# A change to a kernel

A Trainium2 kernel in raw Bass. Each change is traced through the code before it is run; then its result is given, and at the end why.

## The inputs

The reference program's inputs, by name, type and shape:

~~~text
x: float32 [2, 1024, 256]
ctx_768: float32 [2, 77, 192]
L0_attn_Wq: float32 [256, 256]
L0_attn_Wk: float32 [256, 256]
L0_attn_Wv: float32 [256, 256]
L0_attn_Wo: float32 [256, 256]
L0_attn_last_k_init: float32 [63, 16, 16]
L0_attn_last_v_init: float32 [63, 16, 16]
L0_xattn_w_q: float32 [256, 1024]
L0_xattn_w_k: float32 [192, 1024]
L0_xattn_w_v: float32 [192, 1024]
L0_xattn_w_out: float32 [1024, 256]
L0_xattn_b_out: float32 [256]
L0_ffn_shared_w1: float32 [256, 1024]
L0_ffn_shared_b1: float32 [1024]
L0_ffn_shared_w2: float32 [1024, 256]
L0_ffn_shared_b2: float32 [256]
L0_ffn_router_w: float32 [256, 8]
L0_ffn_router_b: float32 [8]
L0_ffn_exp_w1: float32 [8, 256, 1024]
L0_ffn_exp_b1: float32 [8, 1024]
L0_ffn_exp_w2: float32 [8, 1024, 256]
L0_ffn_exp_b2: float32 [8, 256]
~~~

## The kernel

This version passes the check below. Parts that the changes do not touch are left out, as marked.

~~~python
import numpy as np
import concourse.bass as bass
from concourse import mybir
from concourse.alu_op_type import AluOpType as ALU
ACT = mybir.ActivationFunctionType
AX = mybir.AxisListType
F32 = mybir.dt.float32
F32R = mybir.dt.float32r
BF16 = mybir.dt.bfloat16
I32 = mybir.dt.int32
U32 = mybir.dt.uint32
P = 128
EPS = 1e-5
MASKED = -1e30
CREDIT = 64
class Region:
    def __init__(self, nc, start, end):
        self.nc, self.at, self.end = nc, start, end
    def place(self, name, shape, dtype):
        size = int(np.prod(shape[1:])) * (2 if dtype == BF16 else 4)
        t = self.nc.alloc_sbuf_tensor_at(name, shape, dtype, offset=self.at)
        self.at += (size + 63) // 64 * 64
        assert self.at <= self.end, (name, self.at, self.end)
        return t
def sweep(eng, base, pairs, body, stages=3, beside=()):
    lag = stages // 2 * 2
    for k in range(lag):
        body(base + k, k % 2, [n <= k for n in range(stages)])
        if k < len(beside):
            beside[k]()
    with eng.Fori(lag // 2, pairs) as j:
        body(base + j * 2, 0, [True] * stages)
        body(base + j * 2 + 1, 1, [True] * stages)
    for k in range(stages - 1):
        body(base + pairs * 2 + k, k % 2, [n > k for n in range(stages)])
def decoder_layer(nc, x, ctx, wq, wk, wv, wo, last_k, last_v, xq, xk, xv, xo, xb,
                  sw1, sb1, sw2, sb2, rw, rb, ew1, eb1, ew2, eb2, out):
    B, L, D = x.shape
    TOK = B * L
    NT = TOK // P
    TB = L // P
    W1, H, DH = last_k.shape
    W = W1 + 1
    DC = D // P
    CK, CD = ctx.shape[1:]
    XA = xq.shape[1]
    XH = 16
    XD = XA // XH
    HP = XA // P
    FL = XH * CK
    FC = -(-FL // P)
    FLAST = FL - (FC - 1) * P
    E, _, FF = ew1.shape
    KF = FF // P
    BLOCKS = (2 * TOK) // P + E
    HROW = 32
    HG = H * HROW // P
    KW = P + W
    b1_rows = nc.dram_tensor("b1_rows", [3, E + 1, FF], BF16, kind="Internal").ap()
    b2_rows = nc.dram_tensor("b2_rows", [3, E + 2, D], BF16, kind="Internal").ap()
    slot_x = nc.dram_tensor("slot_x", [BLOCKS * P, D], F32, kind="Internal").ap()
    slot_y = nc.dram_tensor("slot_y", [BLOCKS * P, D], F32, kind="Internal").ap()
    xf = x.rearrange("b l d -> (b l) d").rearrange("(t p) d -> p t d", p=P)
    of = out.rearrange("b l d -> (b l) d").rearrange("(t p) d -> p t d", p=P)
# ... lines 65 to 67 left out
    X = keep.place("X", [P, NT, D], F32)
    ident = keep.place("ident", [P, P], F32)
    identb = keep.place("identb", [P, P], BF16)
    window = keep.place("window", [P, 2 * KW], BF16)
    ones = keep.place("ones", [P, P], F32)
    onesb = keep.place("onesb", [P, P], BF16)
    before = keep.place("before", [P, P], F32)
    rw_sb = keep.place("rw_sb", [P, DC, E], F32)
    rb_sb = keep.place("rb_sb", [1, E], F32)
# ... lines 77 to 84 left out
    PLACES = 3
    WN = 2 * KF * D
# ... lines 87 to 106 left out
    xn = reg.place("xn", [P, D], F32)
# ... lines 108 to 114 left out
    V = [reg.place(f"V{i}", [P, H, HROW], F32) for i in range(2)]
# ... lines 116 to 127 left out
    KB = reg.place("KB", [P, B, HP, 2 * CK], F32)
# ... lines 129 to 133 left out
    VZ = P + 2 * CK + P
    VB = reg.place("VB", [P, HP, B, VZ], F32)
# ... lines 136 to 147 left out
    XN3 = reg.place("XN3", [P, NT, D], F32)
    r3c = reg.at
    logits = reg.place("logits", [P, NT, E], F32)
    XN3c = reg.place("XN3c", [P, D], F32)
    xn2 = reg.place("xn2", [P, D], F32)
    xt2h = reg.place("xt2h", [P, DC, P], F32R)
    xt2l = reg.place("xt2l", [P, DC, P], F32R)
    negm2 = reg.place("negm2", [P, XH], F32)
    den2 = reg.place("den2", [P, 2, XH], F32)
    prob2 = [reg.place(f"prob2_{i}", [P, XH, CK], F32) for i in range(2)]
    pth = reg.place("pth", [P, FC, P], F32R)
    ptl = reg.place("ptl", [P, FC, P], F32R)
    x3t = reg.place("x3t", [P, DC, P], F32)
    stats2 = reg.place("stats2", [P, 16], F32)
    stats3 = reg.place("stats3", [P, 16], F32)
# ... lines 163 to 191 left out
    PQ = [nc.alloc_psum_tensor(f"PQ{i}", [P, 2, 512], F32) for i in range(4)]
    RT_SHIFTED, RT_SEL = 2, 10
# ... lines 194 to 197 left out
    def sem(name):
        sems[name] = nc.alloc_semaphore(name)
        return sems[name]
    def split_product(pe, o, left, right, start, stop):
        (lh, ll), (rh, rl) = left, right
        pe.matmul(o, lh, rh, start=start, stop=False)
        pe.matmul(o, lh, rl, start=False, stop=False)
        return pe.matmul(o, ll, rh, start=False, stop=stop)
    passed = sem("passed")
    def pass_waits(eng):
        eng.sem_inc(passed, 1)
    ld = {n: sem("ld_" + n) for n in ("x", "w4", "ctx", "last", "lastv", "xq", "xk", "xv", "xo", "bias",
                                      "small", "brow", "b1r")}
# ... lines 211 to 225 left out
    c_names = ("ln", "xn", "xT", "xh", "xl", "S", "max", "sub", "exp", "sum", "rd", "nrm", "pT", "ph", "pl", "o",
# ... lines 227 to 238 left out
    C = CREDIT
    block_ctx = nc.Block()
    block = block_ctx.__enter__()
    CH_WT, CH_WO, CH_CT, CH_KI, CH_WQ, CH_K, CH_V, CH_A, CH_VW = 0, 2, 3, 4, 5, 7, 9, 11, 19
    CHUNKS = 25
    HALF = FL // 2
    VW_CH = [(b, n) for b in range(B) for n in range(0, FC, 4)]
    def vw_rows(n):
        return P if n < FC - 1 else FLAST
    @block.sync
    def _(sp):
# ... lines 250 to 295 left out
        with sp.Fori(0, BLOCKS) as t:
            sp.dma_start(slot_tiles[bass.ds(t, 1)].rearrange("t p d -> p (t d)"), zeros[:, :]).then_inc(zeroed, 16)
        slot_out = slot_y.rearrange("(t p) d -> t p d", p=P)
        with sp.Fori(2 * NT, BLOCKS) as t:
            sp.dma_start(slot_out[bass.ds(t, 1)].rearrange("t p d -> p (t d)"), zeros[:, :]).then_inc(zeroed, 16)
        def raw_weights(e):
            sp.wait_ge(w_split, 2 * (e + 1))
            sp.dma_start(raw[:, 0:DC * FF].rearrange("p (c f) -> p c f", c=DC),
                         ew1[e].rearrange("(c p) f -> p c f", p=P)).then_inc(ld_raw, 16)
            sp.dma_start(raw[:, DC * FF:].rearrange("p (c n) -> p c n", c=KF),
                         ew2[e].rearrange("(c p) n -> p c n", p=P)).then_inc(ld_raw, 16)
        raw_weights(0)
        sp.wait_ge(c["lgc"], C + NT)
        sp.dma_start(b2r[:, :], b2_rows.rearrange("r e f -> r (e f)")).then_inc(ld["b1r"], 16)
        def load_shared(i, par):
            sp.wait_ge(f["xT"], C + i - 1)
            sp.dma_start(xf_sb[par][:, :], XN3[:, bass.ds(i, 1), :].rearrange("p t d -> p (t d)")).then_inc(f_x[par], 16)
        sp.wait_ge(c["x3c"], C + NT)
        with sp.Fori(0, NT // 2) as j:
            load_shared(j * 2, 0)
# ... lines 316 to 320 left out
        def slots(i, par, on):
            if on[0]:
                sp.wait_ge(f["xT"], C + i - 1)
                sp.dma_start(xf_sb[par][:, :], slot_tiles[bass.ds(i - NT, 1)].rearrange("t p d -> p (t d)")).then_inc(f_x[par], 16)
            if on[2]:
                sp.wait_ge(f["y"], C + i - 1)
                sp.dma_start(slot_out[bass.ds(i - 2 - NT, 1)].rearrange("t p d -> p (t d)"), y_sb[par][:, :]).then_inc(f_st[par], 16)
        sweep(sp, NT, pairs, slots)
        sp.wait_ge(g_done, 16 * NT)
    @block.gpsimd
    def _(pool):
# ... lines 332 to 334 left out
        def did(ins):
            nonlocal steps
            steps += 1
            ins.then_inc(made_steps, 1)
# ... lines 339 to 375 left out
        def step(ins):
            nonlocal bias_steps
            bias_steps += 1
            ins.then_inc(p_steps, 1)
            pool.wait_ge(p_steps, bias_steps)
# ... lines 381 to 395 left out
        pool.wait_ge(made, 3)
        def inverse_deviation(st, s, t):
            pool.wait_ge(s, C + t * 4 + 3)
            pool.tensor_tensor(st[:, 8:9], st[:, 7:8], minus_half[:, :], ALU.pow).then_inc(s, 1)
        with pool.Fori(0, NT) as t:
            inverse_deviation(stats, a["ln"], t)
        def split_weights(g):
            if g < PLACES:
                pool.wait_ge(ld_raw, 32 * (g + 1))
            else:
                pool.wait_ge(ld_raw_pool, 32 * (g - PLACES + 1))
            high, low = wts[:, g % PLACES, 0, :], wts[:, g % PLACES, 1, :]
            pool.tensor_copy(high, raw[:, :]).then_inc(w_split, 1)
            pool.wait_ge(w_split, 2 * g + 1)
            pool.tensor_tensor(low, raw[:, :], high.bitcast(F32), ALU.subtract).then_inc(w_split, 1)
        pool.wait_ge(a["x1"], C + NT)
        pool.wait_ge(ld_raw, 32)
        def cross(i, par, on):
            if on[3]:
                inverse_deviation(stats3, c["ln3"], i - 3)
            if on[0]:
                inverse_deviation(stats2, c["ln"], i)
            if on[1]:
                t = i - 1
                pool.wait_ge(c["xn"], C + t + 1)
                xt = X[:, bass.ds(t, 1), :].rearrange("p t d -> p (t d)")
                pool.tensor_tensor(xt, xt, b_out[:, :], ALU.add).then_inc(c["bo"], 1)
                part = bass.ds(t * (WN // NT), WN // NT)
                high, low = wts[:, 0, 0, part], wts[:, 0, 1, part]
                pool.tensor_copy(high, raw[:, part]).then_inc(c["wh"], 1)
                pool.wait_ge(c["wh"], C + t + 1)
                pool.tensor_tensor(low, raw[:, part], high.bitcast(F32), ALU.subtract).then_inc(c["wl"], 1)
            if on[1]:
                pool.wait_ge(c["rd"], C + t + 1)
                pr = prob2[1 - par][:, :, :]
                pool.tensor_tensor(pr, pr, den2[:, 1, :].unsqueeze(2).broadcast_to([P, XH, CK]), ALU.mult).then_inc(c["nrm"], 1)
        sweep(pool, 0, NT // 2, cross, 4)
        pool.wait_ge(c["wl"], C + NT)
        pool.sem_inc(w_split, 2)
        pool.wait_ge(c["x2"], C + NT)
        pool.wait_ge(c["lgc"], C + NT)
        pool.iota(iota8[:, :], pattern=[[1, E]], base=0, channel_multiplier=0,
                  allow_small_or_imprecise_dtypes=True).then_inc(rt_idx, 1)
        pool.wait_ge(rt_idx, 1)
        pool.iota(iotab[:, :], pattern=[[1, BLOCKS]], base=0, channel_multiplier=0,
                  allow_small_or_imprecise_dtypes=True).then_inc(rt_idx, 1)
        pool.wait_ge(rt_idx, 2)
        split_weights(1)
        pool.wait_ge(zeroed, 16 * (2 * BLOCKS - 2 * NT))
        pool.wait_ge(rt_done, 1)
        for t in range(NT):
            for k in range(2):
                pool.indirect_dma_start(slot_x, bass.IndirectOffsetOnAxis(dest[:, k, t:t + 1], 0),
                                        XN3[:, t, :], None).then_inc(scattered, 16)
        def load_weights(g):
            pool.wait_ge(w_split, 2 * g)
            pool.dma_start(raw[:, 0:DC * FF].rearrange("p (c f) -> p c f", c=DC),
                           ew1[g - 1].rearrange("(c p) f -> p c f", p=P)).then_inc(ld_raw_pool, 16)
            pool.dma_start(raw[:, DC * FF:].rearrange("p (c n) -> p c n", c=KF),
                           ew2[g - 1].rearrange("(c p) n -> p c n", p=P)).then_inc(ld_raw_pool, 16)
# ... lines 456 to 471 left out
        for t in range(NT):
            for k, y in enumerate((ya, yb)):
                pool.indirect_dma_start(y[:, t, :], None, slot_y,
                                        bass.IndirectOffsetOnAxis(dest[:, k, t:t + 1], 0)).then_inc(g_y[t], 16)
    self_qkv, self_s, self_t = PQ[0], PQ[1], PQ[2]
    self_o = PQ[3][:, 0, :].rearrange("p (g n) -> p g n", g=HG)
    self_m = PQ[3][:, 1, :]
    BANKS = ((PQ[0][:, 0, :], 0, 6), (PQ[0][:, 1, :], 6, 12), (PQ[1][:, 0, :], 12, XH))
    cross_x = PQ[1][:, 1, 0:D]
    cross_t = (PQ[2][:, 0, :], PQ[2][:, 1, :], PQ[3][:, 0, :])
    TCH = ((0, 4), (4, 8), (8, FC))
    cross_o = PQ[3][:, 1, 0:D]
    cross_l = PQ[1][:, 0, 512 - E:512]
    cross_x3 = PQ[3][:, 0, D:2 * D]
# ... lines 486 to 489 left out
    def tile_of(t):
        return X[:, bass.ds(t, 1), :].rearrange("p t d -> p (t d)")
    def sweep_self_attention(eng, body):
        for k in range(2):
            body(k, k, [n <= k for n in range(3)] + [True])
        for b in range(B):
            with eng.Fori(b * TB // 2 + 1, (b + 1) * TB // 2 - (b + 1) // B) as j:
                body(j * 2, 0, [True] * 4)
                body(j * 2 + 1, 1, [True] * 4)
            if b + 1 < B:
                for k in range(2):
                    body((b + 1) * TB + k, k, [True] * 4, b + 1)
        for k in range(2):
            body(NT - 2 + k, k, [True] * 3 + [k == 0])
        for k in range(2):
            body(NT + k, k, [n > k for n in range(3)] + [False])
    def before_of(stack):
        places = stack[:, :, :].rearrange("p c (n w) -> p c n w", w=W)
        return places[:, :, 0:4:3, :]
    def twice(keys):
        return keys.unsqueeze(2).broadcast_to([P, keys.shape[1], 2, W])
    def unit(i, par, on, w):
        return C + (i - 1) * 8 + w, on[1] if w >= 0 else on[2], 1 - par if w >= 0 else par
    @block.tensor
    def _(pe):
        def begins(n):
            if n >= 4:
                pe.wait_ge(p_act, n - 3)
                pe.wait_ge(p_dve, n - 3)
            return PQ[n % 4]
        pe.wait_ge(made_steps, 15)
        pe.wait_ge(ld["w4"], 64)
        for ch in range(DC):
# ... lines 523 to 529 left out
        ps = begins(CH_WO)
# ... lines 531 to 536 left out
        ps = begins(CH_CT)
# ... lines 538 to 543 left out
        ps = begins(CH_KI)
# ... lines 545 to 549 left out
        for ch in range(2):
# ... lines 551 to 581 left out
        for n, (b, c0) in enumerate(VW_CH):
            ps = begins(CH_VW + n)
            for ch in range(c0, min(c0 + 4, FC)):
                M = vw_rows(ch)
# ... lines 586 to 596 left out
        def self_attention(i, par, on, starts=0):
# ... lines 598 to 612 left out
            def transposed(w):
                n, is_on, _ = unit(i, par, on, w)
                if not is_on:
                    return
                pe.wait_ge(a["exp"], n + 1)
                pe.wait_ge(a[f"ev{w % 2}"], C + (i - 1) * 4 + w // 2)
                for k in range(3):
                    last = pe.transpose(self_t[:, w % 2, k * P:(k + 1) * P], prob[w % 4][:, k * P:(k + 1) * P], ident[:, :])
                last.then_inc(a["tr"], 1)
# ... lines 622 to 694 left out
        def cross(i, par, on):
            if on[1]:
                batch = bass.ds((i - 1) // TB, 1)
                pe.wait_ge(c["xh"], C + i)
                pe.wait_ge(c["xl"], C + i)
                for k, (ps, h0, h1) in enumerate(BANKS):
                    if k == 0:
                        pe.wait_ge(c["exp"], C + (i - 2) * 2 + 1)
                    else:
                        pe.wait_ge(c["sub"], C + (i - 2) * 2 + k)
                    if k == 2:
                        pe.wait_ge(c["lgc"], C + i - 3)
                    for ch in range(DC):
                        right = [m[:, batch, ch, h0 * CK:h1 * CK].rearrange("p b n -> p (b n)") for m in (Ah, Al)]
                        last = split_product(pe, ps[:, 0:(h1 - h0) * CK], (xt2h[:, ch, :], xt2l[:, ch, :]),
                                             right, ch == 0, ch == 1)
                    last.then_inc(c["S"], 1)
            if on[0]:
                pe.wait_ge(c["xn"], C + i + 1)
                pe.wait_ge(c["xl"], C + i)
                for ch in range(DC):
                    last = pe.transpose(cross_x[:, ch * P:(ch + 1) * P], xn2[:, ch * P:(ch + 1) * P], ident[:, :])
                last.then_inc(c["xT"], 1)
            if on[3]:
                pe.wait_ge(c["xn3"], C + i - 2)
                pe.wait_ge(c["pl"], C + (i - 2) * 3)
                for ch in range(DC):
                    last = pe.transpose(cross_x3[:, ch * P:(ch + 1) * P],
                                        XN3c[:, ch * P:(ch + 1) * P], ident[:, :])
                last.then_inc(c["x3T"], 1)
            if on[2]:
                pe.wait_ge(c["nrm"], C + i - 1)
                flat = prob2[par][:, :, :].rearrange("p h k -> p (h k)")
                for k, (c0, c1) in enumerate(TCH):
                    pe.wait_ge(c["pl"], C + (i - 3) * 3 + k + 1)
                    if k == 2 and on[3]:
                        pe.wait_ge(c["x3"], C + i - 2)
                    for n in range(c0, c1):
                        M = vw_rows(n)
                        last = pe.transpose(cross_t[k][0:M, (n - c0) * P:(n - c0 + 1) * P], flat[:, n * P:n * P + M], ident[:, :])
                    last.then_inc(c["pT"], 1)
            if on[3]:
                pe.wait_ge(c["x3"], C + i - 2)
                if on[1]:
                    pe.wait_ge(c["sub"], C + i * 2)
                pe.wait_ge(c["lgc"], C + i - 3)
                pe.matmul(cross_l, ones[0:1, :], rb_sb[:, :], start=True, stop=False)
                for ch in range(DC):
                    last = pe.matmul(cross_l, x3t[:, ch, :], rw_sb[:, ch, :], start=False, stop=ch == 1)
                last.then_inc(c["lg"], 1)
            if on[2]:
                batch = bass.ds((i - 2) // TB, 1)
                pe.wait_ge(c["x2"], C + i - 2)
                for k, (c0, c1) in enumerate(TCH):
                    pe.wait_ge(c["pl"], C + (i - 2) * 3 + k + 1)
                    for n in range(c0, c1):
                        M = vw_rows(n)
                        right = [m[0:M, batch, n, :].rearrange("p b d -> p (b d)") for m in (VWh, VWl)]
                        last = split_product(pe, cross_o, (pth[0:M, n, :], ptl[0:M, n, :]), right, n == 0, n == FC - 1)
                last.then_inc(c["o"], 1)
        pe.wait_ge(ld["small"], 48)
        sweep(pe, 0, NT // 2, cross, 4)
        pe.wait_ge(rt, RT_SEL)
        pe.matmul(rank_ps, before[:, :], sel.rearrange("p t e -> p (t e)"), start=True, stop=True).then_inc(rt_pe, 1)
        pe.matmul(total_ps, ones[:, :], sel.rearrange("p t e -> p (t e)"), start=True, stop=True).then_inc(rt_pe, 1)
        def experts(routed):
            def body(i, par, on):
                def weights_of(block, rows):
                    if not routed:
                        return (lambda part, lo, n: wts[:, 0, part, lo:lo + n]), (lambda n, at: rows[0:3, at:at + n])
                    width = FF if rows is b1r else D
                    at_block = bass.ds(block - NT, 1)
                    stage = pe.value_load(stage_of[0:1, at_block], min_val=1, max_val=E)
                    place = pe.value_load(place_of[0:1, at_block], min_val=0, max_val=PLACES - 1)
                    if rows is b1r:
                        pe.wait_ge(w_split, stage * 2 + 2)
                    return (lambda part, lo, n: wts[:, bass.ds(place, 1), part, lo:lo + n].rearrange("p o n -> p (o n)"),
                            lambda n, at: rows[0:3, bass.ds(stage * width + at, n)])
                if on[1]:
                    weight, bias = weights_of(i - 1, b1r)
                    pe.wait_ge(f["xh"], C + i)
                    pe.wait_ge(f["xl"], C + i)
                    pe.wait_ge(f["act"], C + i - 2)
                    ps = up_banks[1 - par]
                    for n in range(2):
                        pe.matmul(ps[:, n, :], onesb[0:3, :], bias(512, n * 512), start=True, stop=False)
                    for ch in range(DC):
                        for part in range(2):
                            for n in range(2):
                                pe.matmul(ps[:, n, :], fxh[:, ch, :], weight(part, ch * FF + n * 512, 512), start=False, stop=False)
                        for n in range(2):
                            last = pe.matmul(ps[:, n, :], fxl[:, ch, :], weight(0, ch * FF + n * 512, 512), start=False, stop=ch == 1)
                    last.then_inc(f["up"], 1)
                if on[0]:
                    pe.wait_ge(f_x[par], (i - par) * 8 + 16)
                    pe.wait_ge(f["xl"], C + i)
                    for ch in range(DC):
                        last = pe.transpose(ffn_x[:, ch * P:(ch + 1) * P], xf_sb[par][:, ch * P:(ch + 1) * P], ident[:, :])
                    last.then_inc(f["xT"], 1)
                if on[2]:
                    weight, bias = weights_of(i - 2, b2r)
                    pe.wait_ge(f["hl"], C + (i - 1) * 2)
                    pe.wait_ge(f["y"], C + i - 2)
                    pe.matmul(down_y, onesb[0:3, :], bias(D, 0), start=True, stop=False)
                    for k in range(KF):
                        last = split_product(pe, down_y, (hth[:, k, :], htl[:, k, :]),
                                             [weight(part, DC * FF + k * D, D) for part in range(2)], False, k == KF - 1)
                    last.then_inc(f["dn"], 1)
                if on[1]:
                    pe.wait_ge(f["act"], C + i)
                    pe.wait_ge(f["hl"], C + (i - 1) * 2)
                    for n in range(2):
                        for k in range(4):
                            last = pe.transpose(down_t[:, n, k * P:(k + 1) * P], hact[:, (4 * n + k) * P:(4 * n + k + 1) * P], ident[:, :])
                        last.then_inc(f["hT"], 1)
            return body
# ... lines 811 to 817 left out
    def _(act):
        def copy(o, i, scale=1.0):
            return nc.scalar.activation(o, i, ACT.Copy, scale=scale)
# ... lines 821 to 831 left out
        for ch in range(DC):
# ... lines 833 to 840 left out
        for ch in range(2):
# ... lines 842 to 862 left out
        for n, (b, c0) in enumerate(VW_CH):
# ... lines 864 to 874 left out
        def self_attention(i, par, on, starts=0):
            keys = self_qkv[:, 0, :].rearrange("p (c n) -> p c n", c=4)
            for u in range(8):
# ... lines 878 to 904 left out
                if on[0] and u == 5:
                    act.wait_ge(a["qT"], C + i + 1)
                    copy(qe[par][0:64, :, :].rearrange("p (a c) n -> p a (c n)", a=2), self_qkv[0:64, :, :]).then_inc(a["qE"], 1)
                if on[1]:
                    n, _, _ = unit(i, par, on, u)
                    act.wait_ge(a["max"], n + 1)
                    act.wait_ge(a["tr"], n - 3)
                    if u == 0:
                        act.wait_ge(a["rd"], C + i - 2)
                    for k in range(2):
                        h = 2 * u + k
                        last = nc.scalar.activation(prob[u % 4][:, k * KW:(k + 1) * KW], self_s[:, u % 2, k * KW:(k + 1) * KW],
                                                    ACT.Exp, bias=negm[:, 1 - par, h:h + 1], accum_out=den[:, 1 - par, h:h + 1])
                    last.then_inc(a["exp"], 1)
                if on[0] and u == 7:
                    act.wait_ge(a["kT"], C + i + 1)
                    copy(kst[par][:, 0:4, W:KW], keys).then_inc(a["kA"], 1)
        sweep_self_attention(act, self_attention)
        act.wait_ge(a["x1"], C + NT)
        def cross(i, par, on):
            if on[0]:
                act.wait_ge(c["xT"], C + i + 1)
                copy(xt2h[:, :, :], cross_x.rearrange("p (c n) -> p c n", c=DC)).then_inc(c["xh"], 1)
            if on[3]:
                act.wait_ge(c["x3T"], C + i - 2)
                copy(x3t[:, :, :], cross_x3.rearrange("p (c n) -> p c n", c=DC)).then_inc(c["x3"], 1)
            if on[2]:
                for k, (c0, c1) in enumerate(TCH):
                    act.wait_ge(c["pT"], C + (i - 2) * 3 + k + 1)
                    if k < 2:
                        last = copy(pth[:, c0:c1, :], cross_t[k].rearrange("p (a n) -> p a n", a=4))
                    else:
                        copy(pth[:, c0, :], cross_t[k][:, 0:P])
                        last = copy(pth[0:FLAST, c0 + 1, :], cross_t[k][0:FLAST, P:2 * P])
                    last.then_inc(c["ph"], 1)
            if on[1]:
                act.wait_ge(c["nrm"], C + i - 2)
                act.wait_ge(c["pT"], C + (i - 2) * 3)
                act.wait_ge(c["max"], C + (i - 1) * 3 + 1)
                ps, h0, h1 = BANKS[0]
                for h in range(h0, h1):
                    last = nc.scalar.activation(prob2[1 - par][:, h, :], ps[:, h * CK:(h + 1) * CK], ACT.Exp,
                                                bias=negm2[:, h:h + 1], accum_out=den2[:, 0, h:h + 1])
                last.then_inc(c["exp"], 1)
                act.wait_ge(c["sub"], C + i * 2)
                rest = prob2[1 - par][:, h1:XH, :]
                nc.scalar.activation(rest, rest, ACT.Exp).then_inc(c["exp"], 1)
        sweep(act, 0, NT // 2, cross, 4)
        act.wait_ge(rt, RT_SHIFTED)
        nc.scalar.activation(e8[1][:, :, :], e8[0][:, :, :], ACT.Exp).then_inc(rt_act, 1)
        def experts(routed):
            def body(i, par, on):
                if on[1]:
                    act.wait_ge(f["up"], C + i)
                    act.wait_ge(f["hT"], C + (i - 1) * 2)
                    nc.scalar.activation(hact[:, :].rearrange("p (a n) -> p a n", a=2), up_banks[1 - par][:, :, :], ACT.Gelu).then_inc(f["act"], 1)
                if on[0]:
                    act.wait_ge(f["xT"], C + i + 1)
                    copy(fxh[:, :, :], ffn_x.rearrange("p (c n) -> p c n", c=DC)).then_inc(f["xh"], 1)
                if on[2] and routed:
                    act.wait_ge(f["dn"], C + i - 1)
                    act.wait_ge(f_st[par], (i - par - 2 - NT) * 8 + C)
                    copy(y_sb[par][:, :], down_y).then_inc(f["y"], 1)
                if on[1]:
                    for n in range(2):
                        act.wait_ge(f["hT"], C + (i - 1) * 2 + n + 1)
                        copy(hth[:, 4 * n:4 * n + 4, :], down_t[:, n, :].rearrange("p (a n) -> p a n", a=4)).then_inc(f["hh"], 1)
            return body
        sweep(act, 0, NT // 2, experts(False))
# ... lines 974 to 980 left out
    def _(dve):
        def less_high(o, whole, high):
            return dve.tensor_tensor(o, whole, high.bitcast(F32), ALU.subtract)
# ... lines 984 to 990 left out
        for ch in range(DC):
# ... lines 992 to 1000 left out
        for ch in range(2):
# ... lines 1002 to 1024 left out
        for n, (b, c0) in enumerate(VW_CH):
# ... lines 1026 to 1034 left out
        def layer_norm_steps(o, tile, st, s, free):
            def moments(t):
                pass_waits(dve)
                dve.bn_stats(st[:, 0:6], tile(t)).then_inc(s, 1)
            def variance(t):
                dve.wait_ge(s, C + t * 4 + 1)
                pass_waits(dve)
                dve.bn_aggr(st[:, 6:8], st[:, 0:6]).then_inc(s, 1)
                dve.wait_ge(s, C + t * 4 + 2)
                dve.tensor_scalar(st[:, 7:8], st[:, 7:8], EPS, None, ALU.add).then_inc(s, 1)
            def normalized(t):
                dve.wait_ge(s, C + t * 4 + 4)
                dve.wait_ge(free, C + t)
                return dve.tensor_scalar(o, tile(t), st[:, 6:7], st[:, 8:9], ALU.subtract, ALU.mult)
            return moments, variance, normalized
        dve.wait_ge(p_pe, CHUNKS)
        dve.wait_ge(ld["x"], 16)
        moments, variance, normalized = layer_norm_steps(xn[:, :], tile_of, stats, a["ln"], a["xT"])
# ... lines 1053 to 1062 left out
        def self_attention(i, par, on, starts=0):
            keys = self_qkv[:, 1, :].rearrange("p (c n) -> p c n", c=4)
            for u in range(8):
# ... lines 1066 to 1080 left out
                    dve.tensor_tensor(o_sb[:, :, :], self_o, o_sb[:, :, :], ALU.mult).then_inc(a["on"], 1)
# ... lines 1082 to 1102 left out
                if on[1]:
                    n, _, _ = unit(i, par, on, u)
                    dve.wait_ge(a["S"], n + 1)
                    dve.tensor_reduce(negm[:, 1 - par, 2 * u:2 * u + 2], self_s[:, u % 2, 0:2 * KW].rearrange("p (n k) -> p n k", n=2),
                                      AX.X, ALU.max, negate=True).then_inc(a["max"], 1)
                if on[2] and u == 0:
                    dve.wait_ge(a["exp"], C + (i - 1) * 8)
                    dve.wait_ge(a["rT"], C + i - 2)
                    dve.reciprocal(den[:, par, :], den[:, par, :]).then_inc(a["rc"], 1)
                    dve.wait_ge(a["rc"], C + i - 1)
                    dve.tensor_copy(rden[:, :, :], den[:, par, :].unsqueeze(2).broadcast_to([P, H, HROW])).then_inc(a["rd"], 1)
                if on[2] and u == 6:
                    dve.wait_ge(a["op"], C + i - 1)
                    xt = tile_of(i - 2)
                    dve.tensor_tensor(xt, self_m[:, 0:D], xt, ALU.add).then_inc(a["x1"], 1)
                if on[0] and u == 7:
                    dve.wait_ge(a["kT"], C + i + 1)
# ... lines 1120 to 1122 left out
        dve.wait_ge(a["x1"], C + NT)
        dve.wait_ge(ld["small"], 48)
        def cross(i, par, on):
            if on[3]:
                t = i - 3
                dve.wait_ge(c["o"], C + t + 1)
                dve.wait_ge(c["bo"], C + t + 1)
                xt = tile_of(t)
                dve.tensor_tensor(xt, cross_o, xt, ALU.add).then_inc(c["x2"], 1)
                dve.wait_ge(c["x2"], C + t + 1)
                moments3(t)
                variance3(t)
            if on[0]:
                moments(i)
                variance(i)
            if on[3]:
                normalized3(t).then_inc(c["xn3"], 1)
            if on[0]:
                normalized(i).then_inc(c["xn"], 1)
            if on[3]:
                dve.wait_ge(c["xn3"], C + t + 1)
                dve.tensor_copy(XN3[:, bass.ds(t, 1), :].rearrange("p t d -> p (t d)"), XN3c[:, :]).then_inc(c["x3c"], 1)
            if on[1]:
                dve.wait_ge(c["exp"], C + (i - 1) * 2)
                for k, (ps, h0, h1) in enumerate(BANKS):
                    dve.wait_ge(c["S"], C + (i - 1) * 3 + k + 1)
                    dve.tensor_reduce(negm2[:, h0:h1], ps[:, 0:(h1 - h0) * CK].rearrange("p (h k) -> p h k", k=CK),
                                      AX.X, ALU.max, negate=True).then_inc(c["max"], 1)
                dve.wait_ge(c["max"], C + i * 3)
                dve.wait_ge(c["pT"], C + (i - 2) * 3)
                for ps, h0, h1 in BANKS[1:]:
                    dve.tensor_tensor(prob2[1 - par][:, h0:h1, :], ps[:, 0:(h1 - h0) * CK].rearrange("p (h k) -> p h k", k=CK),
                                      negm2[:, h0:h1].unsqueeze(2).broadcast_to([P, h1 - h0, CK]), ALU.add).then_inc(c["sub"], 1)
            if on[0]:
                dve.wait_ge(c["xh"], C + i + 1)
                less_high(xt2l[:, :, :], cross_x.rearrange("p (c n) -> p c n", c=DC), xt2h[:, :, :]).then_inc(c["xl"], 1)
            if on[2]:
                for k, (c0, c1) in enumerate(TCH):
                    dve.wait_ge(c["ph"], C + (i - 2) * 3 + k + 1)
                    if k < 2:
                        last = less_high(ptl[:, c0:c1, :], cross_t[k].rearrange("p (a n) -> p a n", a=4), pth[:, c0:c1, :])
                    else:
                        less_high(ptl[:, c0, :], cross_t[k][:, 0:P], pth[:, c0, :])
                        last = less_high(ptl[0:FLAST, c0 + 1, :], cross_t[k][0:FLAST, P:2 * P], pth[0:FLAST, c0 + 1, :])
                    last.then_inc(c["pl"], 1)
            if on[1]:
                dve.wait_ge(c["nrm"], C + i - 2)
                dve.wait_ge(c["exp"], C + i * 2)
                h1 = BANKS[0][2]
                dve.tensor_reduce(den2[:, 0, h1:XH], prob2[1 - par][:, h1:XH, :], AX.X, ALU.add).then_inc(c["sum"], 1)
                dve.wait_ge(c["sum"], C + i)
                dve.reciprocal(den2[:, 1, :], den2[:, 0, :]).then_inc(c["rd"], 1)
            if on[3]:
                dve.wait_ge(c["lg"], C + i - 2)
                dve.tensor_copy(logits[:, bass.ds(i - 3, 1), :].rearrange("p t e -> p (t e)"), cross_l).then_inc(c["lgc"], 1)
        moments, variance, normalized = layer_norm_steps(xn2[:, :], tile_of, stats2, c["ln"], c["xT"])
        moments3, variance3, normalized3 = layer_norm_steps(XN3c[:, :], tile_of, stats3, c["ln3"], c["x3T"])
        sweep(dve, 0, NT // 2, cross, 4)
        done = 0
        def route(ins):
            nonlocal done
            done += 1
            ins.then_inc(rt, 1)
            dve.wait_ge(rt, done)
        def over_experts(m):
            return m.unsqueeze(2).broadcast_to([P, NT, E])
        shifted, expd, hot0, hot1, sel_, dest8 = (m[:, :, :] for m in e8)
        peak, total, rtotal = (m[:, :] for m in s16[0:3])
        dve.wait_ge(c["lgc"], C + NT)
        route(dve.tensor_reduce(peak, logits[:, :, :], AX.X, ALU.max))
        route(dve.tensor_tensor(shifted, logits[:, :, :], over_experts(peak), ALU.subtract))
# ... lines 1194 to 1268 left out
        def experts(routed):
            def body(i, par, on):
                if on[0]:
                    dve.wait_ge(f["xh"], C + i + 1)
                    less_high(fxl[:, :, :], ffn_x.rearrange("p (c n) -> p c n", c=DC), fxh[:, :, :]).then_inc(f["xl"], 1)
                if on[2] and not routed:
                    dve.wait_ge(f["dn"], C + i - 1)
                    xt = tile_of(i - 2)
                    dve.tensor_tensor(xt, down_y, xt, ALU.add).then_inc(f["y"], 1)
                if on[1]:
                    for n in range(2):
                        dve.wait_ge(f["hh"], C + (i - 1) * 2 + n + 1)
                        less_high(htl[:, 4 * n:4 * n + 4, :], down_t[:, n, :].rearrange("p (a n) -> p a n", a=4),
                                  hth[:, 4 * n:4 * n + 4, :]).then_inc(f["hl"], 1)
            return body
# ... lines 1284 to 1293 left out
_INS = ['x', 'ctx_768', 'L0_attn_Wq', 'L0_attn_Wk', 'L0_attn_Wv', 'L0_attn_Wo', 'L0_attn_last_k_init',
# ... lines 1295 to 1298 left out
_OUTS = [((2, 1024, 256), 'float32')]
def kernel(**inputs):
# ... lines 1301 to 1306 left out
    for name in _INS:
        a = _np.ascontiguousarray(inputs[name])
        arrays[f"in_{name}_dram"] = a
        args.append(nc.dram_tensor(f"in_{name}_dram", a.shape, _mybir.dt.from_np(a.dtype), kind="ExternalInput").ap())
    for i, (shape, dtype) in enumerate(_OUTS):
        dt = _mybir.dt.from_np(_np.dtype(dtype))
        args.append(nc.dram_tensor(f"out_{i}_dram", shape, dt, kind="ExternalOutput").ap())
# ... lines 1314 to 1317 left out
~~~

## The check

Each version is built for the chip and then run in the instruction-level simulator with its race detector on. The run must end, and the outputs must be finite and agree with the reference within bounds. A version can fail by a data race, a semaphore race, a deadlock, NaN or inf, wrong values, a read of memory that it has not written, or a refusal by the build. The simulator fills memory that was never written with NaN and refuses most reads of bytes that still belong to an earlier tile. The race detector takes semaphore waits and drains, with what follows from them, as order. Queue order serves between TensorE's matmuls and transposes, except in the row-tile case below; on another engine it does not order a compute instruction's write after an earlier compute instruction's read, whatever the distance. It also counts as data races, when nothing orders them, two engines on one PSUM bank and 32-partition quadrant, reads included; two matmuls from different row tiles of one tiling mode into one bank and quadrant; and two Pool instructions in which different Q7 cores both read or both write the same 16 partitions, the cores being counted from each operand's start partition. A wait on an engine's compute instruction covers its earlier compute instructions. Most reads of SBUF or PSUM bytes last written under another tensor's name are refused, padding included.

## Change 1, to the kernel above

~~~diff
--- before.py
+++ after.py
@@ -223,7 +223,7 @@
     a = {n: sem("a_" + n) for n in a_names}
     a_vp = [sem("a_vp0"), sem("a_vp1")]
     a_k0 = sem("a_k0")
-    c_names = ("ln", "xn", "xT", "xh", "xl", "S", "max", "sub", "exp", "sum", "rd", "nrm", "pT", "ph", "pl", "o",
+    c_names = ("ln", "xn", "xT", "xh", "xl", "S", "max", "exp", "rd", "nrm", "pT", "ph", "pl", "o",
                "x2", "bo", "ln3", "xn3", "x3c", "x3T", "x3", "lg", "lgc", "wh", "wl")
     c = {n: sem("c_" + n) for n in c_names}
     rt, rt_act, rt_pe, rt_idx, rt_done = (sem(n) for n in ("rt", "rt_act", "rt_pe", "rt_idx", "rt_done"))
@@ -306,6 +306,7 @@
                          ew2[e].rearrange("(c p) n -> p c n", p=P)).then_inc(ld_raw, 16)
         raw_weights(0)
         sp.wait_ge(c["lgc"], C + NT)
+        sp.wait_ge(c["x3c"], C + NT)
         sp.dma_start(b2r[:, :], b2_rows.rearrange("r e f -> r (e f)")).then_inc(ld["b1r"], 16)
         def load_shared(i, par):
             sp.wait_ge(f["xT"], C + i - 1)
@@ -412,9 +413,9 @@
         pool.wait_ge(ld_raw, 32)
         def cross(i, par, on):
             if on[3]:
-                inverse_deviation(stats3, c["ln3"], i - 3)
-            if on[0]:
-                inverse_deviation(stats2, c["ln"], i)
+                pool.wait_ge(c["rd"], C + i - 2)
+                pr = prob2[1 - par][:, :, :]
+                pool.tensor_tensor(pr, pr, den2[:, 1, :].unsqueeze(2).broadcast_to([P, XH, CK]), ALU.mult).then_inc(c["nrm"], 1)
             if on[1]:
                 t = i - 1
                 pool.wait_ge(c["xn"], C + t + 1)
@@ -425,15 +426,16 @@
                 pool.tensor_copy(high, raw[:, part]).then_inc(c["wh"], 1)
                 pool.wait_ge(c["wh"], C + t + 1)
                 pool.tensor_tensor(low, raw[:, part], high.bitcast(F32), ALU.subtract).then_inc(c["wl"], 1)
-            if on[1]:
-                pool.wait_ge(c["rd"], C + t + 1)
-                pr = prob2[1 - par][:, :, :]
-                pool.tensor_tensor(pr, pr, den2[:, 1, :].unsqueeze(2).broadcast_to([P, XH, CK]), ALU.mult).then_inc(c["nrm"], 1)
-        sweep(pool, 0, NT // 2, cross, 4)
+            if on[0]:
+                inverse_deviation(stats2, c["ln"], i)
+            if on[4]:
+                inverse_deviation(stats3, c["ln3"], i - 4)
+        sweep(pool, 0, NT // 2, cross, 7)
         pool.wait_ge(c["wl"], C + NT)
         pool.sem_inc(w_split, 2)
         pool.wait_ge(c["x2"], C + NT)
         pool.wait_ge(c["lgc"], C + NT)
+        pool.wait_ge(c["x3c"], C + NT)
         pool.iota(iota8[:, :], pattern=[[1, E]], base=0, channel_multiplier=0,
                   allow_small_or_imprecise_dtypes=True).then_inc(rt_idx, 1)
         pool.wait_ge(rt_idx, 1)
@@ -481,8 +483,8 @@
     cross_t = (PQ[2][:, 0, :], PQ[2][:, 1, :], PQ[3][:, 0, :])
     TCH = ((0, 4), (4, 8), (8, FC))
     cross_o = PQ[3][:, 1, 0:D]
-    cross_l = PQ[1][:, 0, 512 - E:512]
-    cross_x3 = PQ[3][:, 0, D:2 * D]
+    cross_l = PQ[3][:, 1, 512 - E:512]
+    cross_x3 = PQ[1][:, 1, D:2 * D]
     up_banks = (PQ[0], PQ[3])
     down_t = PQ[1]
     down_y = PQ[2][:, 0, 0:D]
@@ -693,67 +695,61 @@
         sweep_self_attention(pe, self_attention)
         pe.wait_ge(a["x1"], C + NT)
         def cross(i, par, on):
-            if on[1]:
-                batch = bass.ds((i - 1) // TB, 1)
-                pe.wait_ge(c["xh"], C + i)
-                pe.wait_ge(c["xl"], C + i)
+            if on[2]:
+                batch = bass.ds((i - 2) // TB, 1)
+                pe.wait_ge(c["xh"], C + i - 1)
+                pe.wait_ge(c["xl"], C + i - 1)
                 for k, (ps, h0, h1) in enumerate(BANKS):
-                    if k == 0:
-                        pe.wait_ge(c["exp"], C + (i - 2) * 2 + 1)
-                    else:
-                        pe.wait_ge(c["sub"], C + (i - 2) * 2 + k)
-                    if k == 2:
-                        pe.wait_ge(c["lgc"], C + i - 3)
+                    pe.wait_ge(c["exp"], C + (i - 3) * 3 + k + 1)
                     for ch in range(DC):
                         right = [m[:, batch, ch, h0 * CK:h1 * CK].rearrange("p b n -> p (b n)") for m in (Ah, Al)]
                         last = split_product(pe, ps[:, 0:(h1 - h0) * CK], (xt2h[:, ch, :], xt2l[:, ch, :]),
                                              right, ch == 0, ch == 1)
                     last.then_inc(c["S"], 1)
-            if on[0]:
-                pe.wait_ge(c["xn"], C + i + 1)
-                pe.wait_ge(c["xl"], C + i)
+            if on[1]:
+                pe.wait_ge(c["xn"], C + i)
+                pe.wait_ge(c["xl"], C + i - 1)
+                pe.wait_ge(c["x3"], C + i - 5)
                 for ch in range(DC):
                     last = pe.transpose(cross_x[:, ch * P:(ch + 1) * P], xn2[:, ch * P:(ch + 1) * P], ident[:, :])
                 last.then_inc(c["xT"], 1)
-            if on[3]:
-                pe.wait_ge(c["xn3"], C + i - 2)
-                pe.wait_ge(c["pl"], C + (i - 2) * 3)
-                for ch in range(DC):
-                    last = pe.transpose(cross_x3[:, ch * P:(ch + 1) * P],
-                                        XN3c[:, ch * P:(ch + 1) * P], ident[:, :])
-                last.then_inc(c["x3T"], 1)
-            if on[2]:
-                pe.wait_ge(c["nrm"], C + i - 1)
-                flat = prob2[par][:, :, :].rearrange("p h k -> p (h k)")
+            if on[4]:
+                batch = bass.ds((i - 4) // TB, 1)
+                pe.wait_ge(c["x2"], C + i - 4)
+                pe.wait_ge(c["lgc"], C + i - 5)
                 for k, (c0, c1) in enumerate(TCH):
-                    pe.wait_ge(c["pl"], C + (i - 3) * 3 + k + 1)
-                    if k == 2 and on[3]:
-                        pe.wait_ge(c["x3"], C + i - 2)
-                    for n in range(c0, c1):
-                        M = vw_rows(n)
-                        last = pe.transpose(cross_t[k][0:M, (n - c0) * P:(n - c0 + 1) * P], flat[:, n * P:n * P + M], ident[:, :])
-                    last.then_inc(c["pT"], 1)
-            if on[3]:
-                pe.wait_ge(c["x3"], C + i - 2)
-                if on[1]:
-                    pe.wait_ge(c["sub"], C + i * 2)
-                pe.wait_ge(c["lgc"], C + i - 3)
-                pe.matmul(cross_l, ones[0:1, :], rb_sb[:, :], start=True, stop=False)
-                for ch in range(DC):
-                    last = pe.matmul(cross_l, x3t[:, ch, :], rw_sb[:, ch, :], start=False, stop=ch == 1)
-                last.then_inc(c["lg"], 1)
-            if on[2]:
-                batch = bass.ds((i - 2) // TB, 1)
-                pe.wait_ge(c["x2"], C + i - 2)
-                for k, (c0, c1) in enumerate(TCH):
-                    pe.wait_ge(c["pl"], C + (i - 2) * 3 + k + 1)
+                    pe.wait_ge(c["pl"], C + (i - 4) * 3 + k + 1)
                     for n in range(c0, c1):
                         M = vw_rows(n)
                         right = [m[0:M, batch, n, :].rearrange("p b d -> p (b d)") for m in (VWh, VWl)]
                         last = split_product(pe, cross_o, (pth[0:M, n, :], ptl[0:M, n, :]), right, n == 0, n == FC - 1)
                 last.then_inc(c["o"], 1)
-        pe.wait_ge(ld["small"], 48)
-        sweep(pe, 0, NT // 2, cross, 4)
+            if on[5]:
+                pe.wait_ge(c["xn3"], C + i - 4)
+                if on[1]:
+                    pe.wait_ge(c["xl"], C + i)
+                for ch in range(DC):
+                    last = pe.transpose(cross_x3[:, ch * P:(ch + 1) * P],
+                                        XN3c[:, ch * P:(ch + 1) * P], ident[:, :])
+                last.then_inc(c["x3T"], 1)
+            if on[3]:
+                pe.wait_ge(c["nrm"], C + i - 2)
+                flat = prob2[1 - par][:, :, :].rearrange("p h k -> p (h k)")
+                for k, (c0, c1) in enumerate(TCH):
+                    pe.wait_ge(c["pl"], C + (i - 4) * 3 + k + 1)
+                    for n in range(c0, c1):
+                        M = vw_rows(n)
+                        last = pe.transpose(cross_t[k][0:M, (n - c0) * P:(n - c0 + 1) * P], flat[:, n * P:n * P + M], ident[:, :])
+                    last.then_inc(c["pT"], 1)
+            if on[5]:
+                pe.wait_ge(c["x3"], C + i - 4)
+                if on[4]:
+                    pe.wait_ge(c["x2"], C + i - 3)
+                pe.matmul(cross_l, ones[0:1, :], rb_sb[:, :], start=True, stop=False)
+                for ch in range(DC):
+                    last = pe.matmul(cross_l, x3t[:, ch, :], rw_sb[:, ch, :], start=False, stop=ch == 1)
+                last.then_inc(c["lg"], 1)
+        sweep(pe, 0, NT // 2, cross, 7)
         pe.wait_ge(rt, RT_SEL)
         pe.matmul(rank_ps, before[:, :], sel.rearrange("p t e -> p (t e)"), start=True, stop=True).then_inc(rt_pe, 1)
         pe.matmul(total_ps, ones[:, :], sel.rearrange("p t e -> p (t e)"), start=True, stop=True).then_inc(rt_pe, 1)
@@ -922,34 +918,37 @@
         sweep_self_attention(act, self_attention)
         act.wait_ge(a["x1"], C + NT)
         def cross(i, par, on):
-            if on[0]:
-                act.wait_ge(c["xT"], C + i + 1)
-                copy(xt2h[:, :, :], cross_x.rearrange("p (c n) -> p c n", c=DC)).then_inc(c["xh"], 1)
+            if on[6]:
+                act.wait_ge(c["xn3"], C + i - 5)
+                copy(XN3[:, bass.ds(i - 6, 1), :].rearrange("p t d -> p (t d)"), XN3c[:, :]).then_inc(c["x3c"], 1)
+            if on[2]:
+                act.wait_ge(c["rd"], C + i - 2)
+                act.wait_ge(c["pT"], C + (i - 3) * 3)
+            for k, (ps, h0, h1) in enumerate(BANKS):
+                if on[2]:
+                    act.wait_ge(c["max"], C + (i - 2) * 3 + k + 1)
+                    for h in range(h0, h1):
+                        last = nc.scalar.activation(prob2[par][:, h, :], ps[:, (h - h0) * CK:(h - h0 + 1) * CK], ACT.Exp,
+                                                    bias=negm2[:, h:h + 1], accum_out=den2[:, 0, h:h + 1])
+                    last.then_inc(c["exp"], 1)
+                if on[1] and k == 0:
+                    act.wait_ge(c["xT"], C + i)
+                    act.wait_ge(c["S"], C + (i - 1) * 3)
+                    copy(xt2h[:, :, :], cross_x.rearrange("p (c n) -> p c n", c=DC)).then_inc(c["xh"], 1)
+            if on[5]:
+                act.wait_ge(c["x3T"], C + i - 4)
+                copy(x3t[:, :, :], cross_x3.rearrange("p (c n) -> p c n", c=DC)).then_inc(c["x3"], 1)
             if on[3]:
-                act.wait_ge(c["x3T"], C + i - 2)
-                copy(x3t[:, :, :], cross_x3.rearrange("p (c n) -> p c n", c=DC)).then_inc(c["x3"], 1)
-            if on[2]:
+                act.wait_ge(c["o"], C + i - 3)
                 for k, (c0, c1) in enumerate(TCH):
-                    act.wait_ge(c["pT"], C + (i - 2) * 3 + k + 1)
+                    act.wait_ge(c["pT"], C + (i - 3) * 3 + k + 1)
                     if k < 2:
                         last = copy(pth[:, c0:c1, :], cross_t[k].rearrange("p (a n) -> p a n", a=4))
                     else:
                         copy(pth[:, c0, :], cross_t[k][:, 0:P])
                         last = copy(pth[0:FLAST, c0 + 1, :], cross_t[k][0:FLAST, P:2 * P])
                     last.then_inc(c["ph"], 1)
-            if on[1]:
-                act.wait_ge(c["nrm"], C + i - 2)
-                act.wait_ge(c["pT"], C + (i - 2) * 3)
-                act.wait_ge(c["max"], C + (i - 1) * 3 + 1)
-                ps, h0, h1 = BANKS[0]
-                for h in range(h0, h1):
-                    last = nc.scalar.activation(prob2[1 - par][:, h, :], ps[:, h * CK:(h + 1) * CK], ACT.Exp,
-                                                bias=negm2[:, h:h + 1], accum_out=den2[:, 0, h:h + 1])
-                last.then_inc(c["exp"], 1)
-                act.wait_ge(c["sub"], C + i * 2)
-                rest = prob2[1 - par][:, h1:XH, :]
-                nc.scalar.activation(rest, rest, ACT.Exp).then_inc(c["exp"], 1)
-        sweep(act, 0, NT // 2, cross, 4)
+        sweep(act, 0, NT // 2, cross, 7)
         act.wait_ge(rt, RT_SHIFTED)
         nc.scalar.activation(e8[1][:, :, :], e8[0][:, :, :], ACT.Exp).then_inc(rt_act, 1)
         def experts(routed):
@@ -1123,8 +1122,45 @@
         dve.wait_ge(a["x1"], C + NT)
         dve.wait_ge(ld["small"], 48)
         def cross(i, par, on):
-            if on[3]:
-                t = i - 3
+            def low(k):
+                if not on[4]:
+                    return
+                dve.wait_ge(c["ph"], C + (i - 4) * 3 + k + 1)
+                c0, c1 = TCH[k]
+                if k < 2:
+                    last = less_high(ptl[:, c0:c1, :], cross_t[k].rearrange("p (a n) -> p a n", a=4), pth[:, c0:c1, :])
+                else:
+                    less_high(ptl[:, c0, :], cross_t[k][:, 0:P], pth[:, c0, :])
+                    last = less_high(ptl[0:FLAST, c0 + 1, :], cross_t[k][0:FLAST, P:2 * P], pth[0:FLAST, c0 + 1, :])
+                last.then_inc(c["pl"], 1)
+            def peak(k):
+                if not on[2]:
+                    return
+                ps, h0, h1 = BANKS[k]
+                dve.wait_ge(c["exp"], C + (i - 3) * 3 + k + 1)
+                dve.wait_ge(c["S"], C + (i - 2) * 3 + k + 1)
+                dve.tensor_reduce(negm2[:, h0:h1], ps[:, 0:(h1 - h0) * CK].rearrange("p (h k) -> p h k", k=CK),
+                                  AX.X, ALU.max, negate=True).then_inc(c["max"], 1)
+            if on[6]:
+                dve.wait_ge(c["lg"], C + i - 5)
+                dve.tensor_copy(logits[:, bass.ds(i - 6, 1), :].rearrange("p t e -> p (t e)"), cross_l).then_inc(c["lgc"], 1)
+            low(0)
+            low(1)
+            peak(0)
+            low(2)
+            peak(1)
+            peak(2)
+            if on[1]:
+                dve.wait_ge(c["xh"], C + i)
+                less_high(xt2l[:, :, :], cross_x.rearrange("p (c n) -> p c n", c=DC), xt2h[:, :, :]).then_inc(c["xl"], 1)
+            if on[5]:
+                dve.wait_ge(c["x3c"], C + i - 5)
+                normalized3(i - 5).then_inc(c["xn3"], 1)
+            if on[0]:
+                moments(i)
+                variance(i)
+            if on[4]:
+                t = i - 4
                 dve.wait_ge(c["o"], C + t + 1)
                 dve.wait_ge(c["bo"], C + t + 1)
                 xt = tile_of(t)
@@ -1132,52 +1168,15 @@
                 dve.wait_ge(c["x2"], C + t + 1)
                 moments3(t)
                 variance3(t)
-            if on[0]:
-                moments(i)
-                variance(i)
-            if on[3]:
-                normalized3(t).then_inc(c["xn3"], 1)
+            if on[2]:
+                dve.wait_ge(c["exp"], C + (i - 1) * 3)
+                dve.wait_ge(c["nrm"], C + i - 2)
+                dve.reciprocal(den2[:, 1, :], den2[:, 0, :]).then_inc(c["rd"], 1)
             if on[0]:
                 normalized(i).then_inc(c["xn"], 1)
-            if on[3]:
-                dve.wait_ge(c["xn3"], C + t + 1)
-                dve.tensor_copy(XN3[:, bass.ds(t, 1), :].rearrange("p t d -> p (t d)"), XN3c[:, :]).then_inc(c["x3c"], 1)
-            if on[1]:
-                dve.wait_ge(c["exp"], C + (i - 1) * 2)
-                for k, (ps, h0, h1) in enumerate(BANKS):
-                    dve.wait_ge(c["S"], C + (i - 1) * 3 + k + 1)
-                    dve.tensor_reduce(negm2[:, h0:h1], ps[:, 0:(h1 - h0) * CK].rearrange("p (h k) -> p h k", k=CK),
-                                      AX.X, ALU.max, negate=True).then_inc(c["max"], 1)
-                dve.wait_ge(c["max"], C + i * 3)
-                dve.wait_ge(c["pT"], C + (i - 2) * 3)
-                for ps, h0, h1 in BANKS[1:]:
-                    dve.tensor_tensor(prob2[1 - par][:, h0:h1, :], ps[:, 0:(h1 - h0) * CK].rearrange("p (h k) -> p h k", k=CK),
-                                      negm2[:, h0:h1].unsqueeze(2).broadcast_to([P, h1 - h0, CK]), ALU.add).then_inc(c["sub"], 1)
-            if on[0]:
-                dve.wait_ge(c["xh"], C + i + 1)
-                less_high(xt2l[:, :, :], cross_x.rearrange("p (c n) -> p c n", c=DC), xt2h[:, :, :]).then_inc(c["xl"], 1)
-            if on[2]:
-                for k, (c0, c1) in enumerate(TCH):
-                    dve.wait_ge(c["ph"], C + (i - 2) * 3 + k + 1)
-                    if k < 2:
-                        last = less_high(ptl[:, c0:c1, :], cross_t[k].rearrange("p (a n) -> p a n", a=4), pth[:, c0:c1, :])
-                    else:
-                        less_high(ptl[:, c0, :], cross_t[k][:, 0:P], pth[:, c0, :])
-                        last = less_high(ptl[0:FLAST, c0 + 1, :], cross_t[k][0:FLAST, P:2 * P], pth[0:FLAST, c0 + 1, :])
-                    last.then_inc(c["pl"], 1)
-            if on[1]:
-                dve.wait_ge(c["nrm"], C + i - 2)
-                dve.wait_ge(c["exp"], C + i * 2)
-                h1 = BANKS[0][2]
-                dve.tensor_reduce(den2[:, 0, h1:XH], prob2[1 - par][:, h1:XH, :], AX.X, ALU.add).then_inc(c["sum"], 1)
-                dve.wait_ge(c["sum"], C + i)
-                dve.reciprocal(den2[:, 1, :], den2[:, 0, :]).then_inc(c["rd"], 1)
-            if on[3]:
-                dve.wait_ge(c["lg"], C + i - 2)
-                dve.tensor_copy(logits[:, bass.ds(i - 3, 1), :].rearrange("p t e -> p (t e)"), cross_l).then_inc(c["lgc"], 1)
         moments, variance, normalized = layer_norm_steps(xn2[:, :], tile_of, stats2, c["ln"], c["xT"])
         moments3, variance3, normalized3 = layer_norm_steps(XN3c[:, :], tile_of, stats3, c["ln3"], c["x3T"])
-        sweep(dve, 0, NT // 2, cross, 4)
+        sweep(dve, 0, NT // 2, cross, 7)
         done = 0
         def route(ins):
             nonlocal done
@@ -1189,6 +1188,7 @@
         shifted, expd, hot0, hot1, sel_, dest8 = (m[:, :, :] for m in e8)
         peak, total, rtotal = (m[:, :] for m in s16[0:3])
         dve.wait_ge(c["lgc"], C + NT)
+        dve.wait_ge(c["x3c"], C + NT)
         route(dve.tensor_reduce(peak, logits[:, :, :], AX.X, ALU.max))
         route(dve.tensor_tensor(shifted, logits[:, :, :], over_experts(peak), ALU.subtract))
         assert done == RT_SHIFTED
~~~

### Trace

1. Hunks in diff order.
 - `c_names` loses `sub` and `sum`.
 - sync: `c["x3c"]` wait before the `b2r` load.
 - Pool: order becomes nrm(i-3), bo and wh/wl(i-1), `inverse_deviation` of stats2 (i), then of stats3 (i-4). 7 stages; `x3c` wait before the iotas.
 - PSUM: `cross_l` moves to PQ[3] bank 1 beside `cross_o`; `cross_x3` moves to PQ[1] bank 1 beside `cross_x`.
 - PE: S(i-2), xT(i-1), o(i-4), x3T(i-5), pT(i-3), lg(i-5). The `ld["small"]` wait goes.
 - ACT: x3c(i-6), exp bank 0 (i-2), xh(i-1), exp banks 1 and 2, x3(i-5), ph(i-3).
 - DVE: lgc(i-6), low/peak mix (low i-4, peak i-2), xl(i-1), xn3(i-5), moments and variance (i), x2 with moments3 and variance3 (i-4), rd(i-2), xn(i). Routing waits `x3c`.

2. Sweep trips. B*L = 2048, so NT = 16 and pairs = 8. `stages=7` gives lag 6: i = 0..5 static, Fori(3, 8) gives i = 6..15, and the tail k = 0..5 gives i = 16..21 with `n > k`. Stage 6 is on for i = 6..21, tiles 0..15. Stage 0 is on for 0..15. Every stage sees 16 tiles, and parity is i % 2 throughout. Counts are complete.

3. Removed names. All printed uses of `c["sub"]` and `c["sum"]` are deleted. The PE waits at bank 0 and banks 1, 2 become one wait on `exp`, now three increments per tile, all from ACT. At i = 2 the wait is C-2+k, met by the credit. At i = 9, bank 2 waits C+21, which is tile 6 bank 2. Right.

4. Can S overwrite scores still being read? `peak(k)` reads the bank after S. ACT waits `max` at C+(i-2)*3+k+1 before `Exp`, and PE waits that tile's exp before the next S. DVE, ACT and PE therefore take each bank in turn. The new ACT slice `(h - h0) * CK` is correct for banks 1 and 2; with bias `negm2` it gives exp(s - max). Closed.

5. `negm2` and `den2`. `peak(k)` waits exp of tile i-3 bank k before rewriting `negm2`. ACT waits `rd >= C+i-2`, tile i-3's reciprocal, before the accumulator outputs overwrite `den2[:, 0]`. All 16 heads now get `accum_out`, so the removed reduction has a writer in its place. DVE waits `exp >= C+(i-1)*3` before the reciprocal and `nrm >= C+i-2` before overwriting `den2[:, 1]`. Both directions hold.

6. `prob2`. ACT writes `prob2[par]` for tile i-2; Pool and PE use `prob2[1 - par]` for tile i-3. Before reuse ACT waits `pT >= C+(i-3)*3`, all of tile i-4. Pool's scaling waits `rd`, which follows exp. At i = 18, tile 15 is in buffer 1 and par = 0, so `1 - par` = 1. Indices agree.

7. `xt2h`/`xt2l`: does xh(i-1) overwrite weights that S(i-2) reads? ACT waits `S >= C+(i-1)*3`; i = 9 gives C+24, tile 7 complete. DVE's xl waits xh and inherits that order. xT waits `xl >= C+i-1`, so `cross_x` is free.

8. Shared PQ[1] bank 1. xT(i-1) waits `x3 >= C+i-5`, so ACT's read of tile i-6 is over. x3T(i-5) waits `xl >= C+i` when stage 1 is on, covering both readers of `cross_x`. At i = 17 stage 1 is off, but PE already waited C+16 at i = 16. Reads of the previous `cross_x3` are covered there by the wait inside lg(i-6), x3 >= C+i-5. ACT x3 follows x3T, hence xl, so no two readers meet. These are transposes, with no open accumulation for a start flag to disturb.

9. Shared PQ[3] bank 1. o(i-4) waits `x2 >= C+i-4` and `lgc >= C+i-5`. lg(i-5) waits `x2 >= C+i-3`, so DVE has read tile i-4. The Trainium skill's PSUM page says a first matmul clears bits over the whole bank and quadrant; here o is complete and read before lg starts, and lg is read before the next o. At i = 20 stage 4 is off: does lg(15) race lgc(14)? PE needs `x3 >= C+16`, hence x3T(15), hence xn3(15), issued by DVE after lgc(14) at the head of body 20. A wait on xn3 covers that earlier read. Closed.

10. `cross_t`, `pth`, `ptl`. pT(i-3) bank k waits `pl >= C+(i-4)*3+k+1`, the low pass of tile i-4. ACT's ph(i-3) waits `o >= C+i-3`, so o(i-4) has finished with `pth` and `ptl`. DVE's low for that tile comes in the next body after ph. The last copy covers rows 0..FLAST-1, and the matmul reads only `M` rows.

11. `XN3c` and `x3t`. normalized3(i-5) waits `x3c >= C+i-5` and x3T at C+i-5: both readers of tile i-6. ACT's copy waits `xn3 >= C+i-5`, tile i-6. x3t is rewritten after x3T(i-5), which sits behind lg(i-6) on PE; the wait covers it. ACT writes `XN3` after `a["x1"]` and the chain from DVE.

12. `stats3` now spans bodies. normalized3(i-5) reads columns 6 and 8, then moments3(i-4) writes 0:6 and `variance` rewrites 6:8. Queue order alone would not cover this write after read, but `dve.wait_ge(s, C + t * 4 + 1)` waits on moments3, which covers normalized3. Pool's write of column 8 waits count 3 of the new tile. For the shared counter, normalized3 waits count 4 from Pool before the next moments3 increments, so increments cannot be confused.

13. `stats2` and `xn2`: normalized(i) waits the Pool power of the same body and `xT >= C+i`. moments(i+1) comes later, again behind the count-4 wait. The Pool addition to X tile i-1 waits xn of that tile, and x2(i-4) waits bo at C+i-3. No overlap.

14. Deadlock at middle body i = 9. PE S(7) needs tile 7 xh/xl and tile 6 exp, all body 8. xT(8) needs xn(8) and x3(3), body 8. DVE lgc(3) needs lg(3), PE body 8; low(5) needs ph(5), ACT body 8; peak(7) needs S(7). ACT exp(7) needs peak, rd(6), pT(5); xh(8) needs xT(8), S(7). PE o(5) needs low(5) and lgc(3). DVE xl(8) needs xh(8); xn3(4) needs x3c(3) and Pool's power of tile 4, issued in Pool body 8. x3T(4) needs xn3(4); pT(6) needs nrm(6), first in Pool body 9, on rd(6) from DVE body 8. x2(5) needs o(5). rd(7) needs exp(7) and nrm(6). xn(9) needs Pool body 9, whose earlier waits are rd(6) and xn(8). ACT x3(4) needs x3T(4); ph(6) needs o(5), pT(6). PE lg(4) needs x3(4), x2(5). Every edge points back to an earlier item; no cycle.

15. First and last trips. i = 1: xT waits x3 C-4, below credit. i = 4: o waits lgc C-1. i = 21: DVE lgc(15) waits lg C+16, from PE at i = 20; ACT x3c(15) waits xn3 C+16, same trip. Neither starves.

16. The removed `ld["small"]` wait on PE: `rw_sb` and `rb_sb` are read by lg. DVE still has `dve.wait_ge(ld["small"], 48)` before its cross sweep, and PE reaches lg only through `xn` increments after it. Ordered transitively.

17. lgc(15) is DVE's last work there and x3c(15) is ACT's, and sync, Pool and routing each wait for both. PE's final reads precede lgc. Layouts and PSUM names partly left out stay in bytes released after these waits as far as printed.

18. Operand legality: ACT reads PSUM and SBUF and writes SBUF; Pool touches only SBUF; no buffer grows. Python locals `low` and `peak` sit inside `cross` and do not disturb the later `peak`.

19. Weighing: no fault was found. The riskiest new access is lg(15) at i = 20, with no direct lgc wait; `pe.wait_ge(c["xn3"], C + i - 4)` closes it through DVE order. The forecast is a pass, with residual doubt in unseen overlaps.

Verdict before the run: it passes the check (chance of passing: 88 in 100).

### Result

The version passed the check. It also gave the right result on a Trainium2 chip.

## Why change 1 passed

A near version failed with a data race:

~~~text
RaceCondition: Single-core race (core 0)
WRITE(b2r_135) without proper synchronization with prior op READ(XN3c_121) which is Activation instruction #864, but this WRITE is only synchronized with Activation instructions through #863. The current op is SDMA packets on HWDGE queue of SP (qSPDynamicHW) engines 0,1,2 (#106 on engine 0).
Prior Instruction I-6836 : ACT Activation wait:S[c_xn3]>=80 out=[dt.float32@XN3_119_set+3840:[[4096, 128], [1, 256]]] in=[dt.float32@XN3c_121_set:[[256, 128], [1, 256]], 0, 1, 0] func=ActivationFunctionType.Copy  update:S[c_x3c]++1
[cut]
~~~

From that version to this one:

~~~diff
--- before.py
+++ after.py
@@ -307,4 +307,5 @@
         raw_weights(0)
         sp.wait_ge(c["lgc"], C + NT)
+        sp.wait_ge(c["x3c"], C + NT)
         sp.dma_start(b2r[:, :], b2_rows.rearrange("r e f -> r (e f)")).then_inc(ld["b1r"], 16)
         def load_shared(i, par):
@@ -435,4 +436,5 @@
         pool.wait_ge(c["x2"], C + NT)
         pool.wait_ge(c["lgc"], C + NT)
+        pool.wait_ge(c["x3c"], C + NT)
         pool.iota(iota8[:, :], pattern=[[1, E]], base=0, channel_multiplier=0,
                   allow_small_or_imprecise_dtypes=True).then_inc(rt_idx, 1)
@@ -1187,4 +1189,5 @@
         peak, total, rtotal = (m[:, :] for m in s16[0:3])
         dve.wait_ge(c["lgc"], C + NT)
+        dve.wait_ge(c["x3c"], C + NT)
         route(dve.tensor_reduce(peak, logits[:, :, :], AX.X, ALU.max))
         route(dve.tensor_tensor(shifted, logits[:, :, :], over_experts(peak), ALU.subtract))
~~~

The place most easily broken is the hand-over at the end of the cross phase. The old kernel copied `XN3c` into `XN3` on VectorE, ahead of the last `lgc` increment, so `sp.wait_ge(c["lgc"], C + NT)` covered that read too. The change moves the copy to ScalarE under `on[6]`. For tile 15 it runs at i = 21. `lgc` for tile 15 needs `lg`, which needs ScalarE's `x3` for tile 15 at i = 20, but nothing in that chain waits for the copy.

The near version shows the gap. Its message names ACT instruction #864, waiting `c_xn3` >= 80 = 64 + 16 and writing `XN3` at +3840 = 15 * 256, so tile 15. The `b2r` write was ordered only through #863, likely `x3` of tile 15. The passing version adds `sp.wait_ge(c["x3c"], C + NT)` before that DMA; `x3c` is raised by the copy itself.

The same wait stands before Pool's iotas and before routing; the message names no pair there. The deciding rule comes from the message and the check: bytes whose last reader is on another engine may be rewritten only after a wait that covers that reader. Inside the sweep, `dve.wait_ge(c["x3c"], C + i - 5)` protects `XN3c` before each rewrite.

The trace in hindsight. The forecast was right. Step 17 decided it: `lgc` of tile 15 ends VectorE's part and `x3c` of tile 15 ends ScalarE's, and sync, Pool and routing each have both waits. Steps 8, 9, 11 and 14 recount correctly for the shared banks, `XN3c` and the cycle check. Step 17 rests partly on left-out placements: it never identifies `b2r` as reusing the bytes of `XN3c`, which only the message shows. Step 19 ranked `lg` of tile 15 as riskiest, whereas the near version failed at the hand-over of step 17. The pass settles the doubt about unseen overlaps for the checker, and the chip run gave the right result.

To carry over. When a phase's last read of a buffer moves to another engine, check every later reuse of those bytes for a wait that covers that engine's read, since the old engine's final semaphore may no longer cover it.
